# A change to a kernel

A Trainium2 kernel in raw Bass. Each change is traced through the code before it is run; then its result is given, and at the end why.

## The inputs

The reference program's inputs, by name, type and shape:

~~~text
L0_attn_x: float32 [16, 512, 128]
L0_attn_Wq: float32 [128, 128]
L0_attn_bq: float32 [128]
L0_attn_Wk: float32 [128, 128]
L0_attn_bk: float32 [128]
L0_attn_Wv: float32 [128, 128]
L0_attn_bv: float32 [128]
L0_attn_Wo: float32 [128, 128]
L0_attn_bo: float32 [128]
L0_attn_relative_k: float32 [255, 8]
L0_attn_relative_v: float32 [255, 8]
L0_ffn_router_w: float32 [128, 8]
L0_ffn_router_b: float32 [8]
L0_ffn_w1: float32 [8, 128, 256]
L0_ffn_b1: float32 [8, 256]
L0_ffn_w2: float32 [8, 256, 128]
L0_ffn_b2: float32 [8, 128]
L0_ffn_sw1: float32 [2, 128, 256]
L0_ffn_sb1: float32 [2, 256]
L0_ffn_sw2: float32 [2, 256, 128]
L0_ffn_sb2: float32 [2, 128]
~~~

## The kernel

This version passes the check below. Parts that the changes do not touch are left out, as marked.

~~~python
import math
from contextlib import ExitStack
import numpy as np
import concourse.bass as bass
from concourse import mybir
F32 = mybir.dt.float32
F16 = mybir.dt.float16
U32 = mybir.dt.uint32
U8 = mybir.dt.uint8
ALU = mybir.AluOpType
ACT = mybir.ActivationFunctionType
AX_X = mybir.AxisListType.X
P = 128
B, L, D = 16, 512, 128
H, DK = 16, 8
# ... lines 16 to 19 left out
SCALE = float(np.float32(1.0) / np.sqrt(DK).astype(np.float32))
PAIRS = B // 2
TOK = 2 * L
QT = 4
QUADS = 8
ROWS = QT * QUADS
STEPS = L // ROWS
TWOS = STEPS // 2
RT = L // P
TILES = STEPS * QUADS
REL_K = 3 * QT * DK
RK_COLS = 2 * L - QT
RV_COLS = (L - ROWS) + L
NT = B * L // P
TPB = L // P
DUOS = QUADS // 2
# ... lines 36 to 42 left out
FAR = 2
FAR_COLS = (RT - FAR) * P
KEYS = L + FAR_COLS
START = 1
W_SCALE = 64.0
# ... lines 48 to 70 left out
def attention_ffn(nc, x, w_qkv, cols, rows, wo_t, bo, rk_win, rv_win, rw, rb, w1, w2, b2,
                  sw1, sw2, sb2, b1_cols, consts, rel_scratch, out):
    with ExitStack() as ctx:
        def sb(name, shape, dt=F32):
            return ctx.enter_context(nc.sbuf_tensor(name, shape, dt))
        def sem(name):
            return ctx.enter_context(nc.semaphore(name))
        ps = ctx.enter_context(nc.psum_tensor("ps", [P, 8, 512], F32))
        x_pair = sb("x_pair", [P, 8, D])
        x_batch = x_pair[:, 0:TPB, :]
        attn_t = sb("attn_t", [P, B * L])
# ... lines 82 to 86 left out
        w_qkv_s = sb("w_qkv_s", [P, 3, D])
        wq_split, wk_split, wv_split = (sb(n, [P, 2, D], F16) for n in ("wq_split", "wk_split", "wv_split"))
        wo_s = sb("wo_s", [P, D])
        cols_s, rows_s = sb("cols_s", [P, 3]), sb("rows_s", [P, 3, D])
        bq_col, bk_col, rk_last_col = (cols_s[:, i:i + 1] for i in range(3))
        bq_row, bv_row, rv_last_row = (rows_s[:, i, :] for i in range(3))
        bks_col, bk_far_col = sb("bks_col", [P, 1]), sb("bk_far_col", [P, 1])
        bo_row = sb("bo_row", [P, D])
# ... lines 95 to 99 left out
        w2_h, w2_l = (sb(n, [P, EXPERTS, 2, D], F16) for n in ("w2_h", "w2_l"))
        b1_s = sb("b1_s", [P, EXPERTS, 2])
        b2_s = sb("b2_s", [EXPERTS, D])
        half_pow = sb("half_pow", [P, 8])
        e_const = sb("e_const", [P, TPB])
        settled, settled_rows = sb("settled", [P, 1]), sb("settled_rows", [P, 4])
        stats = sb("stats", [P, 8, 6])
# ... lines 107 to 112 stand in the diff
        k_lo = sb("k_lo", [P, 2, KEYS], F16)
        q_twice = sb("q_twice", [P, 2, TOK], F16)
        q_f = sb("q_f", [P, TOK])
        keys = [sb(f"keys{i}", [P, 8 * KEYS], F16) for i in range(2)]
        k_both = [a[:, 0:4 * KEYS].rearrange("p (h b c) -> p h b c", h=2, b=2) for a in keys]
        k_hi = [a[:, 4 * KEYS:6 * KEYS].rearrange("p (b c) -> p b c", b=2) for a in keys]
        k_swap = [a[:, 6 * KEYS:8 * KEYS].rearrange("p (b c) -> p b c", b=2) for a in keys]
        v_s = sb("v_s", [P, 8, D])
        v_far = sb("v_far", [P, 2, RT - FAR, D])
        q_split = sb("q_split", [P, 2, H, 3, QT, DK], F16)
        q_rel = sb("q_rel", [REL_K, P, 4, DK], F16)
        q_lo_pair = sb("q_lo_pair", [P, 2, TOK], F16)
# ... lines 125 to 128 left out
        rv_step = sb("rv_step", [P, RT, ROWS * DK])
        neg_max = sb("neg_max", [P, QUADS])
        row_sum = [sb(f"row_sum{i}", [P, STEPS * QUADS]) for i in range(2)]
        inv_all = sb("inv_all", [P, 2, PAIRS * STEPS * QUADS], F16)
# ... lines 133 to 139 stand in the diff
        v_masked = sb("v_masked", [P, 2 * ROWS, 4])
        r_masked = sb("r_masked", [P, 8, QT, DK])
        rel_o = sb("rel_o", [P, 4, 32])
        rel_t = sb("rel_t", [P, 2, P])
        spread_other = sb("spread_other", [P, QT * D], F16)
        spread_rows = [a[:, 0:QT * D].rearrange("p (l h d) -> p l h d", l=QT, h=H) for a in (q_hi, spread_other)]
# ... lines 146 to 148 left out
        x1 = q_f[:, 0:TPB * D].rearrange("p (t d) -> p t d", d=D)
        free = keys[0][:].bitcast(F32)
        acc = free[:, 0:8 * D].rearrange("p (s t d) -> p s t d", s=2, t=TPB)
        h_t = free[:, 8 * D:8 * D + 2 * L].rearrange("p (s c) -> p s c", s=2)
# ... lines 153 to 168 left out
        b2_split = sb("b2_split", [3 * 32, D], F16)
        split = keys[0][:, 8 * L:12 * L].rearrange("p (a s c) -> p a s c", a=2, s=2)
        h_hi, h_lo = split[:, 0], split[:, 1]
        halves = probs_t[0][:].rearrange("p q r c -> p (q r c)").bitcast(F16).rearrange("p (a s k c) -> p a s k c", a=2, s=SLOTS, k=2)
        hid_h, hid_l = halves[:, 0], halves[:, 1]
        hid = probs[:].rearrange("p (e k) c -> p e k c", e=SLOTS)
# ... lines 175 to 180 stand in the diff
        first_q_landed, first_k_landed, rk_high = sem("first_q_landed"), sem("first_k_landed"), sem("rk_high")
        x_batch_landed = sem("x_batch_landed")
        var_ready, rstd_ready, xn_ready, xn_tr = sem("var_ready"), sem("rstd_ready"), sem("xn_ready"), sem("xn_tr")
        xn_t_ready, proj_done, hi_ready = sem("xn_t_ready"), sem("proj_done"), sem("hi_ready")
        q_ready, k_ready, nat_ready = sem("q_ready"), sem("k_ready"), sem("nat_ready")
        nat_tr, q_split_low, v_ready = sem("nat_tr"), sem("q_split_low"), sem("v_ready")
        dve_link, ln_link, inv_link = sem("dve_link"), sem("ln_link"), sem("inv_link")
        k_low_ready, q_low_ready, v_far_ready = sem("k_low_ready"), sem("q_low_ready"), sem("v_far_ready")
        q_split_ready, q_rel_tr = sem("q_split_ready"), sem("q_rel_tr")
        q_rel_ready = sem("q_rel_ready")
        stat_ready, rv_landed = sem("stat_ready"), sem("rv_landed")
        score_done, max_done, exp_done, inv_done = sem("score_done"), sem("max_done"), sem("exp_done"), sem("inv_done")
        tr_done, evac_act, evac_dve = sem("tr_done"), sem("evac_act"), sem("evac_dve")
        av_done, rel_reduced, step_link = sem("av_done"), sem("rel_reduced"), sem("step_link")
        rel_tr, rel_t_ready = sem("rel_tr"), sem("rel_t_ready")
        rel_stored = (sem("rel_stored_even"), sem("rel_stored_odd"))
        rel_landed, rel_nat_tr, o_ready, wo_done = sem("rel_landed"), sem("rel_nat_tr"), sem("o_ready"), sem("wo_done")
        inv_t_done, pool_link = sem("inv_t_done"), sem("pool_link")
        spread_ready = sem("spread_ready")
        ffn_link, x1_var, x1_rstd = sem("ffn_link"), sem("x1_var"), sem("x1_rstd")
        hn_ready, hn_tr, h_ready = sem("hn_ready"), sem("hn_tr"), sem("h_ready")
        h_low, hid_high, hid_low = sem("h_low"), sem("hid_high"), sem("hid_low")
        gate_done, gap_ready, comb_ready = sem("gate_done"), sem("gap_ready"), sem("comb_ready")
        comb_tr, comb_t_ready, bias_done, bias_added = sem("comb_tr"), sem("comb_t_ready"), sem("bias_done"), sem("bias_added")
        up_done, gelu_done, down_done, y_used = sem("up_done"), sem("gelu_done"), sem("down_done"), sem("y_used")
        final_ready, stored = sem("final_ready"), sem("stored")
# ... lines 207 to 212 left out
        COPIES = 6
        KEY_COPIES = 12
        counted_first = (xn_low, ln_link, var_ready, rstd_ready, xn_ready, xn_tr, xn_t_ready, proj_done, q_ready, hi_ready, nat_tr, nat_ready, dve_link, k_ready, q_low_ready, k_low_ready,
                   q_split_ready, q_split_low, q_rel_tr, q_rel_ready)
        counted = (bias_added, h_low, hid_high, inv_link, q_copies_landed, k_copies_landed, x_batch_landed, av_done, bias_done, comb_ready, comb_t_ready, comb_tr,
# ... lines 218 to 227 left out
        def first_keys(queue, b, cols, landed):
            queue.wait_ge(k_low_ready, START + b + 1)
            for half in range(2):
                for piece, source in enumerate((k_hi[0], k_lo)):
                    queue.dma_start(k_both[0][64 * piece:64 * piece + 64, half, b, cols], source[64 * half:64 * half + 64, b, cols]).then_inc(landed, 16)
                queue.dma_start(k_swap[0][64 - 64 * half:128 - 64 * half, b, cols], k_hi[0][64 * half:64 * half + 64, b, cols]).then_inc(landed, 16)
        @block.sync
        def _(sp):
            def load(dst, src):
                sp.dma_start(dst, src).then_inc(loaded, 16)
            def load_w(dst, src, landed):
                sp.dma_start(dst, src).then_inc(landed, 16)
# ... lines 240 to 244 left out
            load(w_qkv_s[:], w_qkv)
            load(cols_s[:], cols)
            load(rows_s[:].rearrange("p a d -> p (a d)"), rows.partition_broadcast(P))
# ... lines 248 to 275 left out
            def store_rel(pair, row, s):
                if s % 2 == 0:
                    return
                twos = s // 2
                sp.wait_ge(rel_t_ready, START + pair * TWOS + twos + 1)
# ... lines 281 to 292 stand in the diff
                    sp.dma_start(part(q_lo_pair[64 - 64 * half:128 - 64 * half, 1, :]), part(q_lo[64 * half:64 * half + 64, :])).then_inc(landed, 16)
            def copy_queries(pair):
                sp.wait_ge(stat_ready, START + pair * STEPS * STAT_OPS)
                sp.wait_ge(hi_ready, START + pair * 4 + 4)
                for half in range(2):
                    for copy in range(2):
                        sp.dma_start(q_twice[64 * copy:64 * copy + 64, half, :], q_hi[64 * half:64 * half + 64, :]).then_inc(q_copies_landed, 16)
                sp.wait_ge(q_low_ready, START + pair * 2 + 2)
                for half in range(2):
                    sp.dma_start(q_lo_pair[64 - 64 * half:128 - 64 * half, 1, :], q_lo[64 * half:64 * half + 64, :]).then_inc(q_copies_landed, 16)
            def copy_keys(pair, parity, b):
                sp.wait_ge(k_low_ready, START + pair * 2 + b + 1)
                for half in range(2):
                    for piece, source in enumerate((k_hi[parity], k_lo)):
                        sp.dma_start(k_both[parity][64 * piece:64 * piece + 64, half, b, :], source[64 * half:64 * half + 64, b, :]).then_inc(k_copies_landed, 16)
                    sp.dma_start(k_swap[parity][64 - 64 * half:128 - 64 * half, b, :], k_hi[parity][64 * half:64 * half + 64, b, :]).then_inc(k_copies_landed, 16)
            def pair_windows(pair, parity, first, ahead):
                row = sp.snap(sp.to_reg(pair * 32))
                if not first:
# ... lines 312 to 314 left out
                for s in range(STEPS):
                    if s:
                        value_window(pair, s - 1)
                    elif not first:
# ... lines 319 to 321 left out
                    elif not first:
# ... lines 323 to 327 left out
                    if first:
# ... lines 329 to 359 left out
                b = sp.snap(sp.to_reg(b))
                sp.wait_ge(final_ready, START + b + 1)
                sp.dma_start(out_rows[bass.ds(b, 1), :, :, :].rearrange("b p t d -> (b p) t d"), acc[:, slot, :, :]).then_inc(stored, 16)
            def load_next(b):
# ... lines 364 to 372 stand in the diff
            for i in range(PAIRS // 2 - 1):
                pair_windows(2 * i + 1, 1, False, True)
                pair_windows(2 * i + 2, 0, False, True)
            pair_windows(PAIRS - 1, 1, False, False)
# ... lines 377 to 390 left out
        def _(pool):
            nc.gpsimd.memset(half_pow[:], -0.5).then_inc(setup_pool, 1)
            nc.gpsimd.memset(e_const[:], math.e).then_inc(setup_pool, 1)
            nc.gpsimd.memset(comb[:], 1.0 / NS / W_SCALE).then_inc(setup_pool, 1)
# ... lines 395 to 398 left out
            nc.gpsimd.memset(per_scale[:], 1.0 / W_SCALE).then_inc(setup_pool, 1)
# ... lines 400 to 405 left out
            def normalised(pair):
                pool.wait_ge(rstd_ready, START + pair + 1)
                for t in range(8):
                    nc.gpsimd.tensor_scalar(x_pair[:, t, :], x_pair[:, t, :], mv[:, t, 0:1], rstd[:, t:t + 1],
                                            ALU.subtract, ALU.mult).then_inc(xn_ready, 1)
            def low_queries(pair, b):
                pool.wait_ge(stat_ready, START + pair * STEPS * STAT_OPS)
                pool.wait_ge(hi_ready, START + pair * 4 + 2 + b + 1)
                cols = slice(b * L, (b + 1) * L)
                nc.gpsimd.tensor_tensor(q_lo[:, cols], q_f[:, cols], q_hi[:, cols], ALU.subtract).then_inc(q_low_ready, 1)
            def split_low(pair, b):
                pool.wait_ge(q_split_ready, START + pair * 2 + b + 1)
                natural = q_nat[:, b, :].rearrange("p (l h d) -> p h l d", l=QT, d=DK)
                nc.gpsimd.tensor_tensor(q_split[:, b, :, 2, :, :], natural, q_split[:, b, :, 0, :, :], ALU.subtract).then_inc(q_split_low, 1)
            def far_values(pair, b):
                pool.wait_ge(v_ready, START + pair * 2 + b + 1)
                nc.gpsimd.tensor_tensor(v_far[:, b, :, :], v_s[:, b * RT + FAR:b * RT + RT, :],
                                        rv_last_row[:].unsqueeze(1).broadcast_to([P, RT - FAR, D]), ALU.add).then_inc(v_far_ready, 1)
            def spread_high(s):
                rows = q_twice[:].rearrange("p a (b c) -> p (a b) c", b=2)[:, :, s * ROWS:(s + 1) * ROWS]
                nc.gpsimd.tensor_tensor(stat_hi[s % 2][:].rearrange("p a b q (l h) -> p (a b) (q l) h", h=DK),
                                        rows.unsqueeze(3).broadcast_to([P, 4, ROWS, DK]),
                                        mask8h[:].unsqueeze(1).unsqueeze(1).broadcast_to([P, 4, ROWS, DK]), ALU.mult).then_inc(stat_ready, 1)
            def spread_low(s):
                for odd in range(2):
                    rows = q_lo_pair[:, odd, :].rearrange("p (b q o l) -> p b o q l", b=2, o=2, l=QT)[:, :, odd, s * DUOS:(s + 1) * DUOS, :]
                    out = stat_lo[s % 2][:].rearrange("p b (q o) (l h) -> p b o q l h", o=2, h=DK)[:, :, odd, :, :, :]
                    for b in range(2):
                        last = nc.gpsimd.tensor_tensor(out[:, b, :, :, :], rows[:, b, :, :].unsqueeze(3).broadcast_to([P, DUOS, QT, DK]),
# ... lines 435 to 442 left out
            def deviations_after(b):
                pool.wait_ge(x1_var, START + b + 1)
                nc.gpsimd.tensor_tensor(var_eps[:, 0:TPB], mv[:, 0:TPB, 1], eps[:], ALU.add).then_inc(pool_link, 1)
# ... lines 446 to 450 left out
            def gate_exponentials(b):
# ... lines 452 to 454 left out
                nc.gpsimd.tensor_tensor(e_sum[:], e_pair[:, :, 0], e_pair[:, :, 1], ALU.add).then_inc(pool_link, 1)
                pool.wait_ge(pool_link, START + b * POOL_LINKS + 5)
                nc.gpsimd.tensor_tensor(e_sum[:], e_sum[:], minus_one[:], ALU.pow).then_inc(pool_link, 1)
            def low_weights(n):
# ... lines 459 to 462 left out
                    high, low, weights = w2_h[:, n - EXPERTS, :, :], w2_l[:, n - EXPERTS, :, :], w2_s[:, n - EXPERTS, :, :]
                nc.gpsimd.tensor_tensor(low, weights, high, ALU.subtract).then_inc(w_low, 1)
            def spread_heads(b):
                nc.gpsimd.tensor_tensor(spread_rows[b], head_scaled[:, b, :].unsqueeze(1).unsqueeze(3).broadcast_to([P, QT, H, DK]),
# ... lines 467 to 473 stand in the diff
                    if first and s == GROUP_STEPS:
                        pool.wait_ge(q_copies_landed, START + COPIES * 16)
                    if s >= 2 or not first:
                        pool.wait_ge(score_done, START + (pair * STEPS + s - 1) * QUADS)
# ... lines 478 to 506 left out
                    if not ahead and s == 15:
                        gate_exponentials(0)
            deviations(0)
            for i, split in enumerate((wq_split, wk_split, wv_split)):
# ... lines 511 to 516 stand in the diff
            for i in range(PAIRS // 2 - 1):
                pair_steps(2 * i + 1, False, True)
                pair_steps(2 * i + 2, False, True)
            pair_steps(PAIRS - 1, False, False)
            def gate_weights(b, slot):
# ... lines 522 to 526 left out
                nc.gpsimd.tensor_tensor(chosen[:, :, NS:], pick[:, :, 0, :], pick[:, :, 1, :], ALU.add).then_inc(pool_link, 1)
# ... lines 528 to 532 left out
                nc.gpsimd.tensor_tensor(comb_split[:, :, 1, 0:EXPERTS], chosen[:], comb_split[:, :, 0, 0:EXPERTS],
                                        ALU.subtract).then_inc(comb_ready, 1)
            def low_rows(b, slot, e):
                pool.wait_ge(hid_high, START + b * EXPERTS + e + 1)
                n = slot * EXPERTS + e
                nc.gpsimd.tensor_tensor(hid_l[:, n % SLOTS, :, :], hid[:, n % SLOTS, :, :], hid_h[:, n % SLOTS, :, :],
                                        ALU.subtract).then_inc(hid_low, 1)
# ... lines 540 to 554 left out
        def _(act):
            def rows_t(pair, half, bank):
                act.wait_ge(xn_tr, START + pair * 2 + half + 1)
                nc.scalar.activation(xn_split[:, 0, half * L:(half + 1) * L], ps[:, bank, :], ACT.Copy).then_inc(xn_t_ready, 1)
            def plain_keys(pair, b, bank):
                act.wait_ge(proj_done, START + pair * 6 + b + 1)
                nc.scalar.activation(q_f[:, b * L:(b + 1) * L], ps[:, bank, :], ACT.Copy, scale=1.0 / W_SCALE).then_inc(k_ready, 1)
            def high_keys(pair, parity, b):
                act.wait_ge(k_ready, START + pair * 2 + b + 1)
                plain = q_f[:, b * L:(b + 1) * L]
                nc.scalar.activation(k_hi[parity][:, b, FAR_COLS:KEYS], plain, ACT.Identity, bias=bks_col[:, 0:1])
                nc.scalar.activation(k_hi[parity][:, b, 0:FAR_COLS], plain[:, FAR * P:L], ACT.Identity, bias=bk_far_col[:, 0:1]).then_inc(hi_ready, 1)
            def natural_queries(pair, b, bank):
                act.wait_ge(nat_tr, START + pair * 2 + b + 1)
                nc.scalar.activation(q_nat[:, b, :], ps[:, bank, :], ACT.Copy).then_inc(nat_ready, 1)
            def queries(pair, b, bank):
                act.wait_ge(k_low_ready, START + pair * 2 + b + 1)
                act.wait_ge(proj_done, START + pair * 6 + 2 + b + 1)
                nc.scalar.activation(q_f[:, b * L:(b + 1) * L], ps[:, bank, :], ACT.Identity, bias=bq_col[:, 0:1], scale=1.0 / W_SCALE).then_inc(q_ready, 1)
            def high_queries(pair, b):
                act.wait_ge(q_ready, START + pair * 2 + b + 1)
                nc.scalar.activation(q_hi[:, b * L:(b + 1) * L], q_f[:, b * L:(b + 1) * L], ACT.Copy).then_inc(hi_ready, 1)
# ... lines 577 to 589 stand in the diff
                nc.scalar.activation(high, weights, ACT.Copy, scale=W_SCALE)
                nc.scalar.activation(weights, weights, ACT.Copy, scale=W_SCALE).then_inc(w_high, 1)
            def relative_queries(pair, b, half, bank, first):
                if not first:
                    act.wait_ge(stat_ready, START + (pair * STEPS - 1) * STAT_OPS + 1)
                act.wait_ge(q_rel_tr, START + pair * 4 + b * 2 + half + 1)
                nc.scalar.activation(q_rel[:, :, b * 2 + half, :], bank_h(bank, 8 * P)[0:REL_K, :].rearrange("k (h q) -> k q h", h=DK),
                                     ACT.Copy).then_inc(q_rel_ready, 1)
            def evacuate(pair, s, j):
                for q in (IN_ROUND * j + 2, IN_ROUND * j + 3):
                    act.wait_ge(tr_done, START + pair * TILES + s * QUADS + q + 1)
                    nc.scalar.activation(probs_t[s % 2][:, q, :, :].rearrange("p r c -> p (r c)"), ps[:, tr_bank(q), :], ACT.Copy).then_inc(evac_act, 1)
            def exponentials(pair, parity, s, j, first):
                if s or not first:
                    act.wait_ge(tr_done, START + pair * TILES + (s - 1) * QUADS + IN_ROUND * (j + 1))
                for i in range(IN_ROUND):
                    q = IN_ROUND * j + i
                    act.wait_ge(max_done, START + pair * TILES + s * QUADS + q + 1)
                    nc.scalar.activation(probs[:, q, :], ps[:, i, :], ACT.Exp, bias=neg_max[:, q:q + 1],
                                         accum_out=row_sum[parity][:, s * QUADS + q:s * QUADS + q + 1]).then_inc(exp_done, 1)
            def normalised(b, slot):
                act.wait_ge(x1_rstd, START + b + 1)
                for t in range(TPB):
                    last = nc.scalar.activation(x1[:, t, :], acc[:, slot, t, :], ACT.Identity, bias=shift[:, t:t + 1], scale=rstd[:, t:t + 1])
                last.then_inc(hn_ready, 1)
            def first_h(bank):
                act.wait_ge(hn_tr, START + 1)
                nc.scalar.activation(h_t[:, 0, :], ps[:, bank, :], ACT.Copy).then_inc(h_ready, 1)
                nc.scalar.activation(h_hi[:, 0, :], ps[:, bank, :], ACT.Copy).then_inc(h_ready, 1)
            def score_round(pair, parity, s, j, first, ahead):
                exponentials(pair, parity, s, j, first)
                piece = piece_in(s, j, ahead)
                for b in range(2):
                    if piece == f"rows{b}":
# ... lines 624 to 641 left out
                elif not first:
# ... lines 643 to 653 left out
            def pair_steps(pair, parity, first, ahead):
                if not first:
                    act.wait_ge(inv_done, START + pair - 1)
                for s in range(STEPS):
                    for j in range(ROUNDS):
                        score_round(pair, parity, s, j, first, ahead)
            def prepare_h(b, slot):
                act.wait_ge(hn_tr, START + b + 1)
                nc.scalar.activation(h_t[:, slot, :], ps[:, 0, :], ACT.Copy).then_inc(h_ready, 1)
                nc.scalar.activation(h_hi[:, slot, :], ps[:, 0, :], ACT.Copy).then_inc(h_ready, 1)
            def hidden(b, slot, e):
                n = slot * EXPERTS + e
                act.wait_ge(hid_low, SLOTS + b * EXPERTS + e - SLOTS + 1)
                for k in range(2):
                    act.wait_ge(up_done, START + b * 20 + e * 2 + k + 1)
                    nc.scalar.activation(hid[:, n % SLOTS, k, :], ps[:, up_bank(e, k), :], ACT.Gelu, bias=b1_s[:, e, k:k + 1],
                                         scale=1.0 / W_SCALE).then_inc(gelu_done, 1)
                act.wait_ge(down_done, SLOTS + b * EXPERTS + e - SLOTS + 1)
                act.wait_ge(gelu_done, START + b * 20 + e * 2 + 2)
                nc.scalar.activation(hid_h[:, n % SLOTS, :, :], hid[:, n % SLOTS, :, :], ACT.Copy).then_inc(hid_high, 1)
# ... lines 674 to 679 left out
                        normalised(b + 1, 1 - slot)
                    if ahead and e == 7:
                        prepare_h(b + 1, 1 - slot)
            def prepare_weights(b):
# ... lines 684 to 702 stand in the diff
            act.wait_ge(setup_dve, SETUP_DVE)
            pair_steps(0, 0, True, True)
            for i in range(PAIRS // 2 - 1):
                pair_steps(2 * i + 1, 1, False, True)
# ... lines 707 to 716 left out
        def _(dve):
# ... lines 718 to 739 left out
            def variances(pair):
                dve.wait_ge(ln_link, START + (pair + 1) * LN_LINKS)
                nc.vector.tensor_scalar(var_eps[:], mv[:, :, 1], LN_EPS, None, ALU.add).then_inc(var_ready, 1)
            def low_rows_t(pair, half, bank):
                dve.wait_ge(xn_t_ready, START + pair * 2 + half + 1)
                cols = slice(half * L, (half + 1) * L)
                nc.vector.tensor_tensor(xn_split[:, 1, cols], ps[:, bank, :], xn_split[:, 0, cols], ALU.subtract).then_inc(xn_low, 1)
            def low_keys(pair, parity, b):
                dve.wait_ge(hi_ready, START + pair * 4 + b + 1)
                plain = q_f[:, b * L:(b + 1) * L]
                nc.vector.scalar_tensor_tensor(k_lo[:, b, FAR_COLS:KEYS], plain, bks_col[:, 0:1], k_hi[parity][:, b, FAR_COLS:KEYS], ALU.add, ALU.subtract)
                nc.vector.scalar_tensor_tensor(k_lo[:, b, 0:FAR_COLS], plain[:, FAR * P:L], bk_far_col[:, 0:1], k_hi[parity][:, b, 0:FAR_COLS],
                                               ALU.add, ALU.subtract).then_inc(k_low_ready, 1)
            def first_normalised():
                dve.wait_ge(rstd_ready, START + 1)
                for t in range(8):
                    nc.vector.tensor_scalar(x_pair[:, t, :], x_pair[:, t, :], mv[:, t, 0:1], rstd[:, t:t + 1],
                                            ALU.subtract, ALU.mult).then_inc(xn_ready, 1)
            def first_queries(b, bank):
                dve.wait_ge(proj_done, START + b + 1)
                nc.vector.tensor_scalar(q_f[:, b * L:(b + 1) * L], ps[:, bank, :], 1.0 / W_SCALE, bq_col, ALU.mult, ALU.add).then_inc(q_ready, 1)
            def first_low_queries(b):
# ... lines 762 to 771 stand in the diff
                natural = q_nat[:, b, :].rearrange("p (l h d) -> p h l d", l=QT, d=DK)
                nc.vector.tensor_copy(q_split[:, b, :, 0, :, :], natural).then_inc(dve_link, 1)
                dve.wait_ge(dve_link, START + pair * 2 + b + 1)
                nc.vector.tensor_copy(q_split[:, b, :, 1, :, :], q_split[:, b, :, 0, :, :]).then_inc(q_split_ready, 1)
# ... lines 776 to 779 left out
            def values(pair, b, bank):
                dve.wait_ge(proj_done, START + pair * 6 + 5 + b)
                nc.vector.scalar_tensor_tensor(v_s[:, b * 4:b * 4 + 4, :], ps[:, bank, :].rearrange("p (t c) -> p t c", t=RT), 1.0 / W_SCALE,
                                               bv_row[:].unsqueeze(1).broadcast_to([P, RT, D]), ALU.mult, ALU.add).then_inc(v_ready, 1)
# ... lines 784 to 798 left out
            def reduce_values(pair, s):
                dve.wait_ge(step_link, START + (pair * STEPS + s) * STEP_LINKS + 1)
                for b in range(2):
                    nc.vector.tensor_reduce(attn_t[:, bass.ds(pair * TOK + b * L + s * ROWS, ROWS)],
                                            v_masked[:, b * ROWS:(b + 1) * ROWS, :], op=ALU.add, axis=AX_X)
            def reduce_relative(pair, s):
# ... lines 805 to 807 left out
                nc.vector.tensor_reduce(rel_o[:, at:at + 2, :].rearrange("p a (g h) -> p (a g) h", h=DK), r_masked[:].rearrange("p g l h -> p g h l"),
                                        op=ALU.add, axis=AX_X).then_inc(rel_reduced, 1)
# ... lines 810 to 816 left out
            def score_round(pair, parity, s, j, first, ahead):
                maxima(pair, s, j)
                trailing = (pair, s - 2) if s >= 2 else (pair - 1, STEPS + s - 2)
                products = s >= 2 or not first
# ... lines 821 to 838 left out
                if j == 0:
                    before = (pair, s - 1) if s else (pair - 1, STEPS - 1)
                    transposed = s or not first
# ... lines 842 to 851 left out
                else:
                    if products:
                        rel_out(*trailing)
                    evacuate(pair, s, 0)
# ... lines 856 to 862 stand in the diff
                        first_rows()
                    if (s, j) == (9, 0):
                        first_statistics()
                    if (s, j) == (9, 1):
# ... lines 867 to 892 left out
            def choice_picks(b, link):
                link.wait()
                link(nc.vector.tensor_copy(top_f[:], top_i[:, :, 0:2]))
                nc.vector.tensor_tensor(gap[:], top8[:, :, 1], top8[:, :, 0], ALU.subtract).then_inc(gap_ready, 1)
# ... lines 897 to 900 left out
            def by_query(cols):
                return cols.rearrange("p (c l) -> p l c", l=QT)
            def first_sums(bank):
                dve.wait_ge(rel_nat_tr, START + 1)
                nc.vector.tensor_tensor(o_sum_t, ps[:, bank, :], attn_t[:, 0:L], ALU.add).then_inc(ffn_link, 1)
# ... lines 906 to 909 left out
            def first_residual(bank):
                dve.wait_ge(wo_done, START + 1)
                dve.wait_ge(x_batch_landed, START + 16)
                nc.vector.tensor_tensor(x1, ps[:, bank, :].rearrange("p (t d) -> p t d", t=TPB), x_batch, ALU.add).then_inc(ffn_link, 1)
            def first_rows():
                dve.wait_ge(ffn_link, START + 2)
                nc.vector.tensor_tensor(acc[:, 0, :, :], x1, bo_row[:].unsqueeze(1).broadcast_to([P, TPB, D]), ALU.add).then_inc(ffn_link, 1)
# ... lines 917 to 927 left out
            def first_low():
                dve.wait_ge(h_ready, START + 2)
                nc.vector.tensor_tensor(h_lo[:, 0, :], h_t[:, 0, :], h_hi[:, 0, :], ALU.subtract).then_inc(h_low, 1)
            def first_gates(bank):
                dve.wait_ge(gate_done, START + 1)
                sums = ps[:, bank, 0:TPB * 2 * NE].rearrange("p (t a e) -> p t a e", t=TPB, a=2)
                nc.vector.scalar_tensor_tensor(gates[:], sums[:, :, 0, :], 1.0 / W_SCALE, rb_row[:].unsqueeze(1).broadcast_to([P, TPB, NE]),
                                               ALU.mult, ALU.add).then_inc(ffn_link, 1)
                dve.wait_ge(ffn_link, START + 5)
                nc.vector.scalar_tensor_tensor(gates[:], sums[:, :, 1, :], 1.0 / W_SCALE, gates[:], ALU.mult, ALU.add).then_inc(ffn_link, 1)
            first_links = Links(ffn_link, 6)
            def reciprocals(pair, parity):
# ... lines 940 to 945 left out
                nc.vector.scalar_tensor_tensor(low, row_sum[parity][:], INV_SCALE, high, ALU.mult, ALU.subtract).then_inc(inv_done, 1)
# ... lines 947 to 959 left out
            def pair_steps(pair, parity, first, ahead):
                for s in range(STEPS):
                    for j in range(ROUNDS):
                        score_round(pair, parity, s, j, first, ahead)
            FFN_LINKS = 9
            def prepare_attention(b, link):
                dve.wait_ge(rel_nat_tr, START + b + 1)
                link(nc.vector.tensor_tensor(o_sum_t, ps[:, 0, :], attn_t[:, bass.ds(b * L, L)], ALU.add))
# ... lines 968 to 970 left out
            def prepare_residual(b, slot, link):
                dve.wait_ge(wo_done, START + b + 1)
                rows = acc[:, slot, :, :]
                dve.wait_ge(x_batch_landed, START + (b + 1) * 16)
                link(nc.vector.tensor_tensor(x1, ps[:, 1, :].rearrange("p (t d) -> p t d", t=TPB), x_batch, ALU.add))
                link.wait()
                link(nc.vector.tensor_tensor(rows, x1, bo_row[:].unsqueeze(1).broadcast_to([P, TPB, D]), ALU.add))
# ... lines 978 to 985 left out
            def prepare_low(b, slot):
                dve.wait_ge(h_ready, START + 2 * b + 2)
                nc.vector.tensor_tensor(h_lo[:, slot, :], ps[:, 0, :], h_hi[:, slot, :], ALU.subtract).then_inc(h_low, 1)
            def prepare_gates(b, link):
                dve.wait_ge(gate_done, START + b + 1)
                sums = ps[:, 1, 0:TPB * 2 * NE].rearrange("p (t a e) -> p t a e", t=TPB, a=2)
                link(nc.vector.scalar_tensor_tensor(gates[:], sums[:, :, 0, :], 1.0 / W_SCALE, rb_row[:].unsqueeze(1).broadcast_to([P, TPB, NE]),
                                                    ALU.mult, ALU.add))
                link.wait()
                link(nc.vector.scalar_tensor_tensor(gates[:], sums[:, :, 1, :], 1.0 / W_SCALE, gates[:], ALU.mult, ALU.add))
# ... lines 996 to 998 left out
            def second_biases(b, slot):
                dve.wait_ge(bias_done, START + b + 1)
                nc.vector.scalar_tensor_tensor(acc[:, slot, :, :], ps[:, 1, :].rearrange("p (t d) -> p t d", t=TPB), 1.0 / W_SCALE,
                                               acc[:, slot, :, :], ALU.mult, ALU.add).then_inc(bias_added, 1)
                dve.wait_ge(bias_added, START + b + 1)
            def expert(b, slot, e):
# ... lines 1005 to 1007 left out
                for t in range(TPB):
                    last = nc.vector.scalar_tensor_tensor(acc[:, slot, t, :], ps[:, 6 + e % 2, t * D:(t + 1) * D],
                                                          comb[:, slot, t, e:e + 1], acc[:, slot, t, :], ALU.mult, ALU.add)
# ... lines 1011 to 1032 left out
            def first_setup():
                dve.wait_ge(loaded, 16 * LOADS)
                nc.vector.tensor_scalar(bks_col[:], bk_col[:], SCALE, None, ALU.mult).then_inc(setup_dve, 1)
# ... lines 1036 to 1039 left out
                nc.vector.tensor_tensor(bk_far_col[:], bks_col[:], rk_last_col[:], ALU.add).then_inc(setup_dve, 1)
            def setup():
                nc.vector.tensor_reduce(head_rows[:].rearrange("p b (a h) -> p (b a) h", a=2),
                                        ident.rearrange("p (c l h) -> p c h l", l=QT, h=DK), op=ALU.add, axis=AX_X).then_inc(setup_dve, 1)
# ... lines 1044 to 1046 left out
                nc.vector.tensor_tensor(rk_split[32:64, :], rk3[32:64, :], rk_split[32:64, :], ALU.subtract).then_inc(setup_dve, 1)
# ... lines 1048 to 1057 left out
                low_rows_t(0, half, half)
            for b in range(2):
                first_queries(b, 4 + b)
            for b in range(2):
# ... lines 1062 to 1068 stand in the diff
            dve.wait_ge(setup_dve, SETUP_DVE)
            pair_steps(0, 0, True, True)
            for i in range(PAIRS // 2 - 1):
                pair_steps(2 * i + 1, 1, False, True)
                pair_steps(2 * i + 2, 0, False, True)
            dve.wait_ge(ffn_loaded, 16 * FFN_LOADS)
            for row in (0, 1):
                nc.vector.tensor_scalar(b2_split[32 * row:32 * row + EXPERTS, :], b2_s[:], W_SCALE, None, ALU.mult).then_inc(ffn_setup, 1)
            nc.vector.tensor_scalar(rw_split[:, 0, :], rw_s[:], W_SCALE, None, ALU.mult).then_inc(ffn_setup, 1)
            dve.wait_ge(ffn_setup, 3)
            nc.vector.scalar_tensor_tensor(b2_split[64:64 + EXPERTS, :], b2_s[:], W_SCALE, b2_split[0:EXPERTS, :], ALU.mult, ALU.subtract).then_inc(ffn_setup, 1)
            nc.vector.scalar_tensor_tensor(rw_split[:, 1, :], rw_s[:], W_SCALE, rw_split[:, 0, :], ALU.mult, ALU.subtract).then_inc(ffn_setup, 1)
# ... lines 1081 to 1088 left out
        def _(pe):
# ... lines 1090 to 1092 left out
            def piece_read(pair, piece):
                ahead = pair + 1
                if piece == "rows0":
                    pe.wait_ge(xn_low, START + ahead * 2 + 1)
                elif piece == "rows1":
                    pe.wait_ge(xn_low, START + ahead * 2 + 2)
                elif piece == "keys0":
                    pe.wait_ge(k_ready, START + ahead * 2 + 1)
                elif piece == "keys1":
                    pe.wait_ge(k_ready, START + ahead * 2 + 2)
# ... lines 1103 to 1126 left out
            def next_scores_wait(pair, s, j, first, ahead):
# ... lines 1128 to 1131 left out
                if first and (s, j) == (GROUP_STEPS - 1, ROUNDS - 1):
# ... lines 1133 to 1143 left out
                elif not first:
# ... lines 1145 to 1150 left out
            def projected(split, b, bank):
                cols = slice(b * L, (b + 1) * L)
                nc.tensor.matmul(ps[:, bank, :], split[:, 0, :], xn_split[:, 0, cols], start=True, stop=False)
                nc.tensor.matmul(ps[:, bank, :], split[:, 0, :], xn_split[:, 1, cols], start=False, stop=False)
                return nc.tensor.matmul(ps[:, bank, :], split[:, 1, :], xn_split[:, 0, cols], start=False, stop=True)
            def project_keys(pair, b, bank):
                pe.wait_ge(xn_low, START + pair * 2 + b + 1)
                projected(wk_split, b, bank).then_inc(proj_done, 1)
            def project_queries(pair, b, bank):
                projected(wq_split, b, bank).then_inc(proj_done, 1)
            def natural_queries(pair, b, bank):
                pe.wait_ge(q_ready, START + pair * 2 + b + 1)
                for l in range(QT):
                    rows = q_f[:, b * L:(b + 1) * L].rearrange("p (q l) -> p l q", l=QT)[:, l, :]
                    last = nc.tensor.transpose(ps[:, bank, l * D:(l + 1) * D], rows, ident)
# ... lines 1166 to 1173 left out
            def project_values(pair, b, bank):
                for t in range(RT):
                    out, cols = ps[:, bank, t * D:(t + 1) * D], slice(b * L + t * P, b * L + (t + 1) * P)
                    nc.tensor.matmul(out, xn_split[:, 0, cols], wv_split[:, 0, :], start=True, stop=False)
                    nc.tensor.matmul(out, xn_split[:, 0, cols], wv_split[:, 1, :], start=False, stop=False)
                    last = nc.tensor.matmul(out, xn_split[:, 1, cols], wv_split[:, 0, :], start=False, stop=True)
                last.then_inc(proj_done, 1)
            def group_keys(rows, group):
                start = min(group, RT - FAR) * P
                return rows[:, start:start + L]
            def group_blocks(group):
                far = [(block, True) for block in range(min(RT, group + FAR), RT)]
# ... lines 1186 to 1193 left out
            def relative_terms(s, q):
                near = min(RT, s // GROUP_STEPS + FAR) * P
# ... lines 1196 to 1247 left out
            def value_products(pair, s, b):
# ... lines 1249 to 1257 left out
                for rt, (block, far) in enumerate(group_blocks(group)):
                    for g in range(4):
                        at = b * 64 + (g // 2) * 32
                        cols = probs_t[s % 2][:, :, rt, at:at + 32].rearrange("p q (l h) -> p q l h", l=QT)[:, :, :, (g % 2) * 4:(g % 2) * 4 + 4]
# ... lines 1262 to 1280 left out
            def score_round(pair, parity, s, j, first, ahead):
# ... lines 1282 to 1328 left out
                elif not first:
# ... lines 1330 to 1349 left out
            def pair_steps(pair, parity, first, ahead):
                for s in range(STEPS):
                    for j in range(ROUNDS):
                        score_round(pair, parity, s, j, first, ahead)
# ... lines 1354 to 1369 left out
            def prepare_output(b, bank):
                pe.wait_ge(o_ready, START + b + 1)
                for t in range(TPB):
                    last = nc.tensor.matmul(ps[:, bank, t * D:(t + 1) * D], o_sum_t[:, t * P:(t + 1) * P], wo_s[:], start=True, stop=True)
# ... lines 1374 to 1379 left out
            def prepare_gates(b, slot, bank):
# ... lines 1381 to 1383 left out
                for t in range(TPB):
                    cols = slice(t * P, (t + 1) * P)
                    out = ps[:, bank, t * 2 * NE:(t + 1) * 2 * NE]
                    halves_of = rw_split[:].rearrange("p a e -> p (a e)")
                    nc.tensor.matmul(out, h_hi[:, slot, cols], halves_of, start=True, stop=False)
                    last = nc.tensor.matmul(out, h_lo[:, slot, cols], halves_of, start=False, stop=True)
# ... lines 1390 to 1396 left out
            def second_biases(b, ahead):
# ... lines 1398 to 1400 left out
                for t in range(TPB):
                    last = nc.tensor.matmul(ps[:, 1, t * D:(t + 1) * D], comb_t[:, t * P:(t + 1) * P], b2_split[:], start=True, stop=True)
                last.then_inc(bias_done, 1)
            def up(b, slot, e):
                if e == 0:
                    pe.wait_ge(h_low, START + b + 1)
                for k in range(2):
                    if b is not first_batch or e >= 2:
                        pe.wait_ge(gelu_done, START + b * 20 + e * 2 + k - 3)
                    cols = slice(k * P, (k + 1) * P)
                    nc.tensor.matmul(ps[:, up_bank(e, k), :], w1_h[:, e, cols], h_hi[:, slot, :], start=True, stop=False)
                    nc.tensor.matmul(ps[:, up_bank(e, k), :], w1_h[:, e, cols], h_lo[:, slot, :], start=False, stop=False)
                    nc.tensor.matmul(ps[:, up_bank(e, k), :], w1_l[:, e, cols], h_hi[:, slot, :], start=False, stop=True).then_inc(up_done, 1)
            def down(b, slot, e):
# ... lines 1415 to 1420 left out
                for t in range(TPB):
                    for k in range(2):
                        rows = slice(t * P, (t + 1) * P)
                        y = ps[:, 6 + e % 2, t * D:(t + 1) * D]
                        nc.tensor.matmul(y, hid_h[:, place, k, rows], w2_h[:, e, k, :], start=k == 0, stop=False)
                        nc.tensor.matmul(y, hid_h[:, place, k, rows], w2_l[:, e, k, :], start=False, stop=False)
                        last = nc.tensor.matmul(y, hid_l[:, place, k, rows], w2_h[:, e, k, :], start=False, stop=k == 1)
# ... lines 1428 to 1449 left out
                rows_t(0, half, half)
            pe.wait_ge(setup_dve, SETUP_FIRST)
            for b in range(2):
                pe.wait_ge(qkv_low, 3)
# ... lines 1454 to 1460 stand in the diff
            pe.wait_ge(k_low_ready, START + 2)
            for half in range(2):
                relative_queries(0, 1, half, 2 + half)
            pe.wait_ge(q_rel_ready, START + 4)
# ... lines 1465 to 1481 left out
def relative_windows(table_k, table_v):
# ... lines 1483 to 1486 left out
    rows, cols = np.arange(QT)[:, None], np.arange(RK_COLS)[None, :]
    keys = table_k[at(cols - (L - QT) - rows)]
    rk = np.ascontiguousarray(keys.transpose(0, 2, 1).reshape(QT * DK, RK_COLS))
    part, cols = np.arange(P)[:, None], np.arange(RV_COLS)[None, :]
    rv = np.ascontiguousarray(table_v[at(part - cols + (L - P))].reshape(P, RV_COLS * DK))
# ... lines 1492 to 1501 left out
def kernel(**inputs):
# ... lines 1503 to 1506 left out
    arrays = {"x": given["L0_attn_x"].reshape(B * L, D)}
    arrays["w_qkv"] = np.stack([given["L0_attn_" + name].T for name in ("Wq", "Wk", "Wv")], 1)
    last_k, last_v = (np.tile(given["L0_attn_relative_" + name][2 * MAX_LEN - 2], H) for name in ("k", "v"))
    arrays["cols"] = np.stack([given["L0_attn_bq"], given["L0_attn_bk"], last_k], 1)
    arrays["rows"] = np.concatenate([given["L0_attn_bq"], given["L0_attn_bv"], last_v])
# ... lines 1512 to 1525 left out
    args.append(nc.dram_tensor("out", (B * L, D), F32, kind="ExternalOutput").ap())
    attention_ffn(nc, *args)
    r = run_bass_kernel_spmd(nc, [in_map], core_ids=[0])
    return r.results[0]["out"].reshape(B, L, D)
~~~

## The check

Each version is built for the chip and then run in the instruction-level simulator with its race detector on. The run must end, and the outputs must be finite and agree with the reference within bounds. A version can fail by a data race, a semaphore race, a deadlock, NaN or inf, wrong values, a read of memory that it has not written, or a refusal by the build. The simulator fills memory that was never written with NaN and refuses most reads of bytes that still belong to an earlier tile. The race detector takes semaphore waits and drains, with what follows from them, as order. Queue order serves between TensorE's matmuls and transposes, except in the row-tile case below; on another engine it does not order a compute instruction's write after an earlier compute instruction's read, whatever the distance. It also counts as data races, when nothing orders them, two engines on one PSUM bank and 32-partition quadrant, reads included; two matmuls from different row tiles of one tiling mode into one bank and quadrant; and two Pool instructions in which different Q7 cores both read or both write the same 16 partitions, the cores being counted from each operand's start partition. A wait on an engine's compute instruction covers its earlier compute instructions. Most reads of SBUF or PSUM bytes last written under another tensor's name are refused, padding included.

## Change 1, to the kernel above

~~~diff
--- before.py
+++ after.py
@@ -107,6 +107,7 @@
         mv = sb("mv", [P, 8, 2])
         var_eps = sb("var_eps", [P, 8])
         rstd = sb("rstd", [P, 8])
+        first_wk = sb("first_wk", [P, D])
         xn_t = sb("xn_t", [P, TOK])
         xn_split = xn_t[:].bitcast(F16).rearrange("p (a c) -> p a c", a=2)
         q_hi = sb("q_hi", [P, TOK], F16)
@@ -133,7 +134,7 @@
         head_rows, head_scaled = sb("head_rows", [P, 2, H]), sb("head_scaled", [P, 2, H])
         probs = sb("probs", [P, QUADS, L])
         probs_t = [sb(f"probs_t{i}", [P, QUADS, RT, P]) for i in range(2)]
-        first_k = attn_t[:, TOK:2 * TOK].rearrange("p (b c) -> p b c", b=2)
+        first_xn = attn_t[:, TOK:2 * TOK]
         w1_s = attn_t[:, 3 * TOK:3 * TOK + EXPERTS * HID].rearrange("p (e h) -> p e h", e=EXPERTS)
         w2_s = attn_t[:, 3 * TOK + EXPERTS * HID:3 * TOK + 2 * EXPERTS * HID].rearrange("p (e k d) -> p e k d", e=EXPERTS, k=2)
         rk3 = probs[0:REL_K, 5:7, :].rearrange("p a c -> p (a c)")[:, 0:RK_COLS]
@@ -175,6 +176,7 @@
         loaded, w1_loaded, w2_loaded, ffn_loaded = sem("loaded"), sem("w1_loaded"), sem("w2_loaded"), sem("ffn_loaded")
         w_high, w_low, ffn_setup = sem("w_high"), sem("w_low"), sem("ffn_setup")
         qkv_high, qkv_low, xn_low = sem("qkv_high"), sem("qkv_low"), sem("xn_low")
+        first_rows, first_high = sem("first_rows"), sem("first_high")
         setup_dve = sem("setup_dve")
         setup_pool = sem("setup_pool")
         x_landed, q_copies_landed, k_copies_landed = sem("x_landed"), sem("q_copies_landed"), sem("k_copies_landed")
@@ -281,12 +283,12 @@
                 for a in range(4):
                     cols = slice((4 * twos + a) * P, (4 * twos + a + 1) * P)
                     sp.dma_start(rel_scratch[bass.ds(row, 32), cols], rel_t[32 * a:32 * a + 32, twos % 2, :]).then_inc(rel_stored[twos % 2], 16)
-            def first_queries(cols, landed):
+            def first_queries(cols, landed, both):
                 def part(rows):
                     return rows.rearrange("p (b c) -> p b c", b=2)[:, :, cols]
                 sp.wait_ge(hi_ready, START + 2)
                 for half in range(2):
-                    for copy in range(2):
+                    for copy in range(2) if both else (1 - half,):
                         sp.dma_start(part(q_twice[64 * copy:64 * copy + 64, half, :]), part(q_hi[64 * half:64 * half + 64, :])).then_inc(landed, 16)
                 sp.wait_ge(q_low_ready, START + 2)
                 for half in range(2):
@@ -364,9 +366,9 @@
                 sp.wait_ge(rel_nat_tr, START + b)
                 sp.wait_ge(x1_var, START + b)
                 load_rel(b)
-            first_queries(slice(0, P), first_q_landed)
+            first_queries(slice(0, P), first_q_landed, False)
             first_keys(sp, 1, slice(0, L), first_k_landed)
-            first_queries(slice(P, L), q_copies_landed)
+            first_queries(slice(P, L), q_copies_landed, True)
             for b in range(2):
                 first_keys(sp, b, slice(L, KEYS), k_copies_landed)
             pair_windows(0, 0, True, True)
@@ -467,7 +469,8 @@
                                         m4.unsqueeze(2).unsqueeze(3).broadcast_to([P, QT, H, DK]), ALU.mult).then_inc(spread_ready, 1)
             def pair_steps(pair, first, ahead):
                 if first:
-                    pool.wait_ge(first_q_landed, COPIES * 16)
+                    pool.wait_ge(first_high, 2)
+                    pool.wait_ge(first_q_landed, 4 * 16)
                 else:
                     pool.wait_ge(q_copies_landed, START + (pair + 1) * COPIES * 16)
                 for s in range(STEPS):
@@ -511,6 +514,11 @@
                 pool.wait_ge(qkv_high, i + 1)
                 nc.gpsimd.tensor_tensor(split[:, 1, :], w_qkv_s[:, i, :], split[:, 0, :], ALU.subtract).then_inc(qkv_low, 1)
             pool.wait_ge(setup_dve, SETUP_FIRST)
+            pool.wait_ge(hi_ready, START + 2)
+            for half in range(2):
+                rows = slice(64 * half, 64 * half + 64)
+                nc.gpsimd.tensor_copy(q_twice[rows, half, :].rearrange("p (b c) -> p b c", b=2)[:, :, 0:P],
+                                      q_hi[rows, :].rearrange("p (b c) -> p b c", b=2)[:, :, 0:P]).then_inc(first_high, 1)
             for b in range(2):
                 split_low(0, b)
             pair_steps(0, True, True)
@@ -577,13 +585,10 @@
             def first_high_queries(b):
                 act.wait_ge(q_ready, START + b + 1)
                 nc.scalar.activation(q_hi[:, b * L:(b + 1) * L], q_f[:, b * L:(b + 1) * L], ACT.Copy).then_inc(hi_ready, 1)
-            def first_plain_keys(b, bank):
+            def first_high_keys(b, bank):
                 act.wait_ge(proj_done, START + 2 + b + 1)
-                nc.scalar.activation(first_k[:, b, :], ps[:, bank, :], ACT.Copy, scale=1.0 / W_SCALE).then_inc(k_ready, 1)
-            def first_high_keys(b):
-                act.wait_ge(k_ready, START + b + 1)
-                nc.scalar.activation(k_hi[0][:, b, FAR_COLS:KEYS], first_k[:, b, :], ACT.Identity, bias=bks_col[:, 0:1])
-                nc.scalar.activation(k_hi[0][:, b, 0:FAR_COLS], first_k[:, b, FAR * P:L], ACT.Identity, bias=bk_far_col[:, 0:1]).then_inc(hi_ready, 1)
+                nc.scalar.activation(k_hi[0][:, b, FAR_COLS:KEYS], ps[:, bank, :], ACT.Identity, bias=bks_col[:, 0:1]).then_inc(k_ready, 1)
+                nc.scalar.activation(k_hi[0][:, b, 0:FAR_COLS], ps[:, bank, FAR * P:L], ACT.Identity, bias=bk_far_col[:, 0:1]).then_inc(hi_ready, 1)
             def high_weights(n):
                 act.wait_ge(w1_loaded if n < EXPERTS else w2_loaded, (2 if n < EXPERTS else 4) * 16)
                 high, weights = (w1_h[:, n, :], w1_s[:, n, :]) if n < EXPERTS else (w2_h[:, n - EXPERTS, :, :], w2_s[:, n - EXPERTS, :, :])
@@ -684,19 +689,22 @@
                 act.wait_ge(comb_tr, START + b + 1)
                 nc.scalar.activation(comb_t[:], bank_h(0, L)[0:3 * 32, :], ACT.Copy).then_inc(comb_t_ready, 1)
             act.wait_ge(loaded, 16 * LOADS)
+            nc.scalar.activation(first_wk[:], w_qkv_s[:, 1, :], ACT.Copy, scale=SCALE).then_inc(first_rows, 1)
             for i, (split, scale) in enumerate(((wq_split, 1.0), (wk_split, SCALE), (wv_split, 1.0))):
                 nc.scalar.activation(split[:, 0, :], w_qkv_s[:, i, :], ACT.Copy, scale=W_SCALE * scale)
                 nc.scalar.activation(w_qkv_s[:, i, :], w_qkv_s[:, i, :], ACT.Copy, scale=W_SCALE * scale).then_inc(qkv_high, 1)
             for half in range(2):
                 rows_t(0, half, half)
+            for half in range(2):
+                act.wait_ge(xn_low, START + half + 1)
+                nc.scalar.activation(first_xn[:, half * L:(half + 1) * L], ps[:, half, :], ACT.Copy).then_inc(first_rows, 1)
             nc.scalar.activation(rk_split[:], rk3, ACT.Copy).then_inc(rk_high, 1)
             act.wait_ge(setup_dve, SETUP_FIRST)
             for b in range(2):
                 first_high_queries(b)
             for b in range(2):
-                first_plain_keys(b, 2 + b)
                 natural_queries(0, b, 6 + b)
-                first_high_keys(b)
+                first_high_keys(b, 2 + b)
             first_keys(act, 0, slice(0, L), first_k_landed)
             for b in range(2):
                 relative_queries(0, b, 0, 2 * b, True)
@@ -762,10 +770,10 @@
                 dve.wait_ge(hi_ready, START + b + 1)
                 cols = slice(b * L, (b + 1) * L)
                 nc.vector.tensor_tensor(q_lo[:, cols], q_f[:, cols], q_hi[:, cols], ALU.subtract).then_inc(q_low_ready, 1)
-            def first_low_keys(b):
+            def first_low_keys(b, bank):
                 dve.wait_ge(hi_ready, START + 2 + b + 1)
-                nc.vector.scalar_tensor_tensor(k_lo[:, b, FAR_COLS:KEYS], first_k[:, b, :], bks_col[:, 0:1], k_hi[0][:, b, FAR_COLS:KEYS], ALU.add, ALU.subtract)
-                nc.vector.scalar_tensor_tensor(k_lo[:, b, 0:FAR_COLS], first_k[:, b, FAR * P:L], bk_far_col[:, 0:1], k_hi[0][:, b, 0:FAR_COLS],
+                nc.vector.scalar_tensor_tensor(k_lo[:, b, FAR_COLS:KEYS], ps[:, bank, :], bks_col[:, 0:1], k_hi[0][:, b, FAR_COLS:KEYS], ALU.add, ALU.subtract)
+                nc.vector.scalar_tensor_tensor(k_lo[:, b, 0:FAR_COLS], ps[:, bank, FAR * P:L], bk_far_col[:, 0:1], k_hi[0][:, b, 0:FAR_COLS],
                                                ALU.add, ALU.subtract).then_inc(k_low_ready, 1)
             def split_queries(pair, b):
                 dve.wait_ge(nat_ready, START + pair * 2 + b + 1)
@@ -856,7 +864,7 @@
                     if piece == "rows1":
                         low_rows_t(pair + 1, 1, PIECE_BANK)
                     evacuate(pair, s, 1)
-                if (s, j) == (0, 1) and not first:
+                if (s, j) == (7 if ahead else 4, 1) and not first:
                     reciprocals(pair - 1, 1 - parity)
                 if not ahead:
                     if (s, j) == (8, 1):
@@ -1062,7 +1070,7 @@
                 first_low_queries(b)
             for b in range(2):
                 split_queries(0, b)
-                first_low_keys(b)
+                first_low_keys(b, 2 + b)
             setup()
             for b in range(2):
                 first_relative_queries(b, 2 * b + 1)
@@ -1454,7 +1462,8 @@
                 pe.wait_ge(xn_low, START + b + 1)
                 project_queries(0, b, 4 + b)
             for b in range(2):
-                project_keys(0, b, 2 + b)
+                pe.wait_ge(first_rows, b + 2)
+                nc.tensor.matmul(ps[:, 2 + b, :], first_wk[:], first_xn[:, b * L:(b + 1) * L], start=True, stop=True).then_inc(proj_done, 1)
                 natural_queries(0, b, 6 + b)
             for half in range(2):
                 relative_queries(0, 0, half, half)
~~~

### Trace

1. The hunks, in order.
- New SBUF tensor `first_wk` [128,128] fp32, 512 bytes a partition.
- View `first_k` is renamed `first_xn`, same bytes `attn_t[:, 1024:2048]`.
- New semaphores `first_rows`, `first_high`.
- SP `first_queries` gains `both`; copies into `q_twice` shrink to `copy = 1 - half` when false.
- The first call gets False (`first_q_landed`), the second True (`q_copies_landed`).
- Pool `pair_steps`: waits `first_high >= 2`, `first_q_landed >= 64`.
- Pool: two new `tensor_copy` from `q_hi` into `q_twice`, after `hi_ready >= 3`.
- ACT `first_plain_keys` removed; `first_high_keys` reads PSUM banks 2 and 3, increments `k_ready` and `hi_ready`.
- ACT set-up: `first_wk` written from `w_qkv_s[:, 1, :]`; `first_xn` from banks 0 and 1.
- ACT first-pair loop reordered accordingly.
- DVE `first_low_keys` reads PSUM banks 2 and 3.
- DVE `reciprocals` moves from (0,1) to (7,1) or (4,1).
- DVE call passes bank `2 + b`.
- PE: `project_keys(0, ...)` replaced by one fp32 matmul `first_wk` by `first_xn`.

2. The name `first_rows`. The DVE block prints `def first_rows():` and calls `first_rows()` in `score_round`. Does the new semaphore clash with it? The def stands inside `def _(dve):`, so it is a local of that function and the nested call resolves to it. The ACT and PE blocks have no printed definition of that name and see the semaphore. No clash.

3. `first_wk` and its neighbours on ACT. The ACT stream after `act.wait_ge(loaded, 16 * LOADS)` runs:
- A0: `activation(first_wk[:], w_qkv_s[:, 1, :], ACT.Copy, scale=SCALE).then_inc(first_rows, 1)`, reads slice 1.
- i=0: A1 reads slice 0 into `wq_split[:, 0]`; A2 reads and writes slice 0, `qkv_high` = 1.
- i=1: A3 reads slice 1 into `wk_split[:, 0]`; A4 is `activation(w_qkv_s[:, i, :], w_qkv_s[:, i, :], ACT.Copy, scale=W_SCALE * scale)`, which overwrites slice 1.
- i=2: the same on slice 2.
The read in A0 is of loaded data, covered by the wait on `loaded`. Is the write A4 ordered after the read A0? Between them stand A1, A2, A3 and no wait or drain. The first printed wait on `first_rows` is on PE, `pe.wait_ge(first_rows, b + 2)`, far later and on another engine. The check states that outside TensorE queue order does not order a write after an earlier read, whatever the distance. By that rule A0 and A4 are an unordered read and write of 512 bytes on all 128 partitions.

4. That finding has to be squared with the passing code, where A3 also reads slice 1 right before A4, and `high_weights` has the same pair. The difference on the page: A3 carries no `then_inc`, and the pair's only increment sits on A4, whereas A0 carries its own increment that ACT never waits for. Elsewhere the kernel guards a read after a write on one engine with self-waits, as `dve.wait_ge(dve_link, ...)` and `act.wait_ge(gelu_done, ...)` show; neither is an overwrite after a read. The Trainium skill does not say how a detector groups an instruction without an increment. So the passing pair is unexplained by the stated rule and leaves doubt, but it supplies no line that orders A0 before A4. The suspicion stays open.

5. `first_xn` and banks 0, 1. ACT `rows_t` reads bank `half`, then DVE `low_rows_t` reads it after `xn_t_ready` and increments `xn_low`. The new copy waits `xn_low >= START + half + 1`, that is 2 and 3, so DVE has left that bank. `first_rows` runs 1 (A0), 2, 3. PE waits 2 for b=0 and 3 for b=1, matching the halves written; these also cover A0's write of `first_wk`. PE's `relative_queries(0, 0, half, half)` overwrites banks 0, 1 after both waits. The bytes are written under `attn_t` and read under it. `reduce_values` of pair 1 overwrites columns 1024 to 2047 long after, behind matmuls that follow on PE. Closed.

6. The matmul. Both operands fp32 in SBUF, 512 columns, one bank: legal. The value is SCALE·Wk·xn without W_SCALE, and the new readers apply no `1.0 / W_SCALE`; bias `bks_col` is already scaled. `proj_done` still goes to 4 and 5, met by `START + 2 + b + 1`. Values agree. Earlier users of banks 2, 3: none printed.

7. Banks 2 and 3, new readers. ACT reads bank 2+b twice, increments `hi_ready` to 4 (b=0) and 5 (b=1). DVE waits `START + 2 + b + 1` = 4, 5, so the engines do not share the bank. PE next writes these banks in `relative_queries(0, 1, half, 2 + half)`, behind `pe.wait_ge(k_low_ready, START + 2)`. `q_low_ready` is separate; `k_low_ready` reaches 3 after `first_low_keys(1)`, which covers both banks. That wait closes it. `k_ready` keeps two increments, so `START + ahead * 2 + 1` = 4 for pair 1 holds.

8. `q_twice`, columns 0 to 127 of each batch. SP half 0 writes partitions 64–127 of plane 0, half 1 writes partitions 0–63 of plane 1. Pool writes partitions 0–63 of plane 0 and 64–127 of plane 1. All four pieces are written once. `first_q_landed`: 2 + 2 DMAs = 64, matching `4 * 16`. Other waits on that semaphore, if any, are left out. The second call still gives 6 DMAs.

9. Pool cores. Copy 0 covers partitions 0–63 with cores 0–3. Copy 1 starts at 64, so counted from the start it is cores 0–3 on partitions 64–127. The two copies share no partitions. Next comes `split_low(0, 0)` on all 128 partitions, where partitions 64–79 belong to core 4 against core 0 in copy 1. Its wait is `q_split_ready`, not `first_high`. The tensors differ (`q_nat`, `q_split` against `q_hi`, `q_twice`). If the rule goes by partitions alone this is a race; if by bytes, not. For the same bytes: `spread_high(0)` reads `q_twice` behind `first_high >= 2`, and `low_queries(1, b)` reads `q_hi` after that wait too. The Trainium skill, GPSIMD Engine Reference, asks for a wait on the producer's semaphore between cores, and that wait is there. A possible second race, weaker.

10. `reciprocals`. It reads `row_sum[1 - parity]` of pair−1 and increments `inv_done`. ACT rewrites that buffer in pair+1 behind `act.wait_ge(inv_done, START + pair - 1)`: for pair 2 the value 2, the first call, made in step 7 of pair 1. Safe, no cycle. In pair 7 the call is at step 4, before `first_rows()` at (8,1). The readers of `inv_all` and the waits inside `reciprocals` are left out.

11. Forecast. Counts, values and PSUM hand-overs close on printed lines. Open are A0 against A4 on `w_qkv_s[:, 1, :]`, present on every schedule at the very start of ACT's stream, and the possible Pool core overlap after copy 1. Both are data races; the first would be met first, with the doubt noted in step 4. A data race is expected.

Verdict before the run: it fails with a data race (chance of passing: 40 in 100).

### Result

The version failed with a data race.

~~~text
RaceCondition: Serialization hazard (Pool instruction with Q7 core 0 reading SBUF partitions 64-79 then Pool instruction with Q7 core 4 reading SBUF partitions 64-79): the earlier instruction is Pool instruction #21 and engine Pool is only synchronized with Pool instructions through #19 when the current instruction issues; two Q7 cores both reading, or both writing, the same 16 SBUF partitions at the same time can corrupt data and hang the Pool engine (seen on trn2 hardware). Make the Pool engine wait for the earlier instruction's completion before it issues the current one.
Earlier instruction:
I-2723 :  PL TensorCopy out=[dt.float16@q_twice_set+132096:[[2048, 64], [512, 2], [1, 128]]] in=[dt.float16@q_hi_set+65536:[[1024, 64], [512, 2], [1, 128]]]  update:S[first_high]++1
Current instruction:
I-2725 :  PL TensorTensor wait:S[q_split_ready]>=2 out=[dt.float16@q_split_set+64:[[3072, 128], [96, 16], [1, 32]]] in=[dt.float32@x_pair_set:[[1024, 128], [8, 16], [128, 4], [1, 8]], dt.float16@q_split_set:[[3072, 128], [96, 16], [1, 32]]] op=AluOpType.subtract  update:S[q_split_low]++1
~~~

## Trying a fix

Step 9 of the trace found this fault. Pool #21 is the `q_twice` copy with `rows` at 64, core 0 on partitions 64-79. The subtract of `split_low(0, 0)` puts core 4 there, and its `q_split_ready` wait covers Pool only through #19. A `first_high` wait must precede it.

~~~diff
--- before.py
+++ after.py
@@ -520,4 +520,5 @@
                 nc.gpsimd.tensor_copy(q_twice[rows, half, :].rearrange("p (b c) -> p b c", b=2)[:, :, 0:P],
                                       q_hi[rows, :].rearrange("p (b c) -> p b c", b=2)[:, :, 0:P]).then_inc(first_high, 1)
+            pool.wait_ge(first_high, 2)
             for b in range(2):
                 split_low(0, b)
~~~

Both copies increment `first_high` before the new wait, so it can be met, and it completes them before `split_low` issues. The copies themselves take disjoint partitions. The later wait for 2 stays true. The remaining risk is a fault hidden behind this one: a left-out reader of `first_q_landed` that still expects 96, or the moved `reciprocals` against left-out lines. The ACT pair of step 3 precedes the reported instruction, which lowers that doubt. Chance of passing: 82 in 100.

The patched version passed the check.

The run confirms that the wait behind both copies cures the reported race and that no other fault hid behind it in the check; the patched version was not run on a chip. The patch gives up the overlap of the last copy with `split_low(0, 0)`. It also leaves `pool.wait_ge(first_high, 2)` in `pair_steps`, now redundant on the first pair. No other printed place needs the same mend.

## Why change 1 failed

The check's rule decides: two Pool instructions in which different Q7 cores both read the same 16 partitions, unordered, race even on different tensors. Before the change `split_low` followed Pool instructions on 128 partitions, as far as printed, so the cores matched. The message says such harm was seen on trn2 hardware; whether this version would meet it on a chip was not run.

The trace in hindsight. The forecast of a data race was right, but by a wrong leading cause. Step 11 said of the ScalarE pair on `w_qkv_s[:, 1, :]` "the first would be met first": false, the Pool pair was reported. The patched version keeps both ScalarE lines unchanged and passes, so the check does not object to the pair of steps 3 and 4, and step 11's "Both are data races" is false of that pair under the check; no printed line shows why, and the chip is not settled by it. Step 9 named the real pair yet called it "weaker", although the check's rule is worded by partitions. The message settles that doubt: partitions, not bytes. Steps 6, 8 and 10 rested partly on left-out lines.

To carry over. When a change adds or moves a Pool instruction, or changes the partition at which one of its operands starts, map Q7 cores to partitions from each operand's start, for it and for the Pool instructions before and after it. Where different cores of two of them both read, or both write, the same 16 partitions, check that a wait covering the earlier one's completion, or an explicit drain, stands before the later one, whichever tensors they touch.
